# Cross-attention with adapter tokens, then a quantised ternary feed-forward with convolution

A Trainium2 kernel in raw Bass, and a series of changes to it. Each change is traced through the code, then its result is given.

The kernel handles 64 sequences in 16 groups of four. A trip of `run_groups` has 32 halves; in one trip every engine attends group g, projects group g + 1, finishes group g - 1 and runs the tail (halves 32 and up) of `finish` for group g - 2. `project` normalises, transposes and projects the inputs, `attend` runs the softmax with the last four tokens normalised apart, and `finish` runs the feed-forward through the four `GB` tiles, the `HT` tiles in `HP`, and `psF`, which is PSUM bank 7. The engines run separate instruction streams, and named semaphores with running targets from `g.count(per, k)` order writers and readers.

## The inputs

The reference program's inputs, by name, type and shape:

~~~text
x: float32 [64, 128, 256]
ctx_768: float32 [64, 128, 192]
L0_xattn_Wq: float32 [256, 1024]
L0_xattn_Wk: float32 [192, 1024]
L0_xattn_Wv: float32 [192, 1024]
L0_xattn_Wo: float32 [1024, 256]
L0_xattn_bo: float32 [256]
L0_xattn_q_down: float32 [256, 32]
L0_xattn_q_up: float32 [32, 1024]
L0_xattn_q_alpha: float32 [1]
L0_xattn_k_down: float32 [192, 32]
L0_xattn_k_up: float32 [32, 1024]
L0_xattn_k_alpha: float32 [1]
L0_xattn_v_down: float32 [192, 32]
L0_xattn_v_up: float32 [32, 1024]
L0_xattn_v_alpha: float32 [1]
L0_xattn_o_down: float32 [1024, 32]
L0_xattn_o_up: float32 [32, 256]
L0_xattn_o_alpha: float32 [1]
L0_xattn_Wk_ipa: float32 [192, 1024]
L0_xattn_Wv_ipa: float32 [192, 1024]
L0_ffn_w1: float32 [1024, 256]
L0_ffn_conv_w: float32 [1024, 1, 3]
L0_ffn_conv_b: float32 [1024]
L0_ffn_w2: float32 [256, 1024]
~~~

## The kernel

This version passes the check below. Parts that the changes do not touch are left out, as marked.

~~~python
from contextlib import ExitStack
import concourse.bass as bass
from concourse import mybir
F32 = mybir.dt.float32
F32R = mybir.dt.float32r
BF16 = mybir.dt.bfloat16
ALU = mybir.AluOpType
ACT = mybir.ActivationFunctionType
AX = mybir.AxisListType
P = 128
SEQS, TOK, DM = 64, 128, 256
CD = 192
CH = CD // 2
HEADS, DH = 16, 64
ID = HEADS * DH
RANK = 32
IPA = 4
ORG = TOK - IPA
HID = 1024
NB = 4
GROUPS = SEQS // NB
T = NB * TOK
PAIRS = HEADS // 2
QUADS = HEADS // 4
CHUNKS = QUADS * NB
HALVES = 2 * CHUNKS
CT = HID // P
LN_EPS = 1e-5
CLIP = 1e-5
MAGIC = 12582912.0
UNITS = 2 + 6 * QUADS
U_Q, U_K, U_V = (0, 3), (1, 4), (2, 5)
N_STATS, N_VAR, N_POW, N_NORM = 0, 3, 4, 6
N_XT = 8
N_CIN = 7
N_CSPLIT = 8
N_KI = 10
N_Q, N_K, N_V = (10, 14), (11, 15), (13, 16)
N_QUAD = (0, 8, 15, 23)
TERNARY = 5
TERNARY_SUM = TERNARY + 4
M_FIN = 2
M_SCALE = 1
EARLY_HALVES = N_XT + 2
M_X2 = (4, 7)
M_STATS = 7
M_POW, M_NORM = 9, 9
M_QT, M_BC1 = 13, 14
M_F1 = 15
M_TILE = (0, 1, 2, 4, 5, 6, 8, 9)
M_LAG = (1, 1, 2, 3, 3)
M_HOFF = 4
M_HMAX = M_F1 + M_TILE[-1] + M_HOFF
M_HT, M_BC2 = M_HMAX + 2, M_HMAX + 4
M_Q2 = M_HMAX + 5
M_F2 = (M_HMAX + 8, M_HMAX + 10)
M_COPY = M_Q2 + 2
Q2_DVE = CT - CT // 4
FINISH_HALVES = M_F2[1] + M_FIN + 1
class At:
    def __init__(self, off, reg=None, lo=None, hi=None):
        self.off, self.reg = off, reg
        self.lo, self.hi = (off, off) if reg is None else (lo, hi)
    def shift(self, k):
        return At(self.off + k, self.reg, self.lo + k, self.hi + k)
    def exists(self, first=0):
        return self.lo >= first and self.hi < GROUPS
    def count(self, per, k):
        return per * self.off + k if self.reg is None else self.reg * per + (per * self.off + k)
def chunk_at(g, s):
    return (g.shift(-1), s + CHUNKS) if s < 0 else (g, s)
def quad_at(n):
    return N_QUAD.index(n) if n in N_QUAD else None
def tile_at(n):
    return M_TILE.index(n) if n in M_TILE else -1
def need(eng, sem, value):
    if isinstance(value, int) and value <= 0:
        return
    eng.wait_ge(sem, value)
def run_groups(eng, steps):
    for g in (0, 1):
        for n in range(HALVES):
            steps(At(g), n)
    with eng.Fori(2, GROUPS - 1) as reg:
        for n in range(HALVES):
            steps(At(0, reg, 2, GROUPS - 2), n)
    for g in (GROUPS - 1, GROUPS, GROUPS + 1):
        for n in range(HALVES):
            steps(At(g), n)
def program(nc, x, ctxT, cipaT, Wq, Wk, Wv, Wo, bo, q_downT, q_up, k_downT, k_up, v_downT, v_up, o_downT, o_up,
            alphas, Wk_ipa, Wv_ipa, w1T, conv_w, conv_b, w2T, out):
    with ExitStack() as ctx:
        def sb(name, shape, dt=F32):
            return ctx.enter_context(nc.sbuf_tensor(name, shape, dt))
        def sem(name):
            return ctx.enter_context(nc.semaphore(name))
        WQ = [sb(f"WQ{i}", [P, 2, ID], F32R) for i in "hl"]
        WK = [sb(f"WK{i}", [P, ID], F32R) for i in "hl"]
        WKR = [sb(f"WKR{i}", [P, ID], F32R) for i in "hl"]
        WV = [sb(f"WV{i}", [P, ID], F32R) for i in "hl"]
        WVR = [sb(f"WVR{i}", [P, ID], F32R) for i in "hl"]
        WO = [sb(f"WO{i}", [P, PAIRS, DM], F32R) for i in "hl"]
        W1 = sb("W1", [P, 2, HID], BF16)
        W2 = sb("W2", [P, CT, DM], BF16)
        BO = sb("BO", [P, DM])
        CW = sb("CW", [P, CT, 3])
        CB = sb("CB", [P, CT])
        WD = sb("WD", [P, 2])
        IDF = sb("IDF", [P, P])
        IDB = sb("IDB", [P, P], BF16)
        ONES = sb("ONES", [P, 1])
        HALF = sb("HALF", [P, NB])
        XIN = sb("XIN", [P, NB, DM])
        CRAW = sb("CRAW", [P, T])
        RRAW = sb("RRAW", [P, T])
        KI = RRAW[:, 0:PAIRS * NB * IPA].rearrange("p (k n) -> p k n", k=PAIRS)
        XT = [sb(f"XT{i}", [P, 2, T], F32R) for i in "hl"]
        CTH = [sb(f"CT{i}", [P, T], F32R) for i in "hl"]
        CTR = sb("CTR", [P, T], F32R)
        QM = sb("QM", [P, PAIRS, 2, T])
        KT = sb("KT", [P, PAIRS, NB, TOK])
        V = sb("V", [P, NB, ID])
        SM = [sb(f"SM{i}", [P, 4, TOK]) for i in range(2)]
        PT = sb("PT", [P, 4, TOK])
        OT = [[sb(f"OT{i}{c}", [P, 2, TOK], F32R) for c in range(2)] for i in "hl"]
        OF = sb("OF", [P, 2, TOK])
        MX = [sb(f"MX{i}", [P, 8]) for i in range(2)]
        SU = [sb(f"SU{i}", [P, 8]) for i in range(2)]
        RC = [sb(f"RC{i}", [P, 8]) for i in range(2)]
        XRES = sb("XRES", [P, NB, DM])
        X2 = sb("X2", [P, NB, DM])
        Q1T = sb("Q1T", [P, 2, T], BF16)
        BC = sb("BC", [P, T])
        GBS = sb("GBS", [P, 4, NB, TOK])
        GB = [GBS[:, i] for i in range(4)]
        HP = sb("HP", [P, CT // 2, T, 2])
        BS = [sb(f"BS{i}", [P, NB, 6]) for i in range(2)]
        MV = [sb(f"MV{i}", [P, NB, 2]) for i in range(2)]
        VE = [sb(f"VE{i}", [P, NB]) for i in range(2)]
        RS = [sb(f"RS{i}", [P, NB]) for i in range(2)]
        AM = [sb(f"AM{i}", [P, NB]) for i in range(2)]
        AR = [sb(f"AR{i}", [P, NB]) for i in range(2)]
        AS = [sb(f"AS{i}", [P, NB]) for i in range(2)]
        AD = [sb(f"AD{i}", [P, NB]) for i in range(2)]
        SMALL = sb("SMALL", [P, 8])
        IDLE = sb("IDLE", [P, 2 + QUADS])
        HT = [HP[:, j // 2, :, j % 2] for j in range(CT)]
        h_flat = HP[:].rearrange("p k t i -> p (k t i)")
        h_rows = h_flat.rearrange("p (j t) -> p j t", j=CT)
        XN2 = h_rows[:, 6:8, :].rearrange("p a (b d) -> p (a b) d", d=DM)
        Q1 = h_rows[:, 5, :].bitcast(BF16).rearrange("p (b d) -> p b d", d=DM)
        Q2 = [h_rows[:, j, 0:T // 2].bitcast(BF16) for j in range(CT)]
        OUTT = h_rows[:, 0:NB, T // 2:T]
        HM = GB[1]
        PS = ctx.enter_context(nc.psum_tensor("PS", [P, 8, 512], F32))
        psS = PS[:, 0, :].rearrange("p (h k) -> p h k", h=4)
        psT = PS[:, 1, :].rearrange("p (h k) -> p h k", h=4)
        psO = PS[:, 2, 0:2 * TOK].rearrange("p (a k) -> p a k", a=2)
        psY = [PS[:, 3 + i, :].rearrange("p (b d) -> p b d", b=2) for i in range(2)]
        psU = [PS[:, 5 + i, :] for i in range(2)]
        psF = PS[:, 7, :]
        consts, ident = sem("consts"), sem("ident")
        small_in = [sem(f"small_in{i}") for i in range(3)]
# ... lines 164 to 185 left out
        xres_in, xres_done, x2_done = sem("xres_in"), sem("xres_done"), sem("x2_done")
        ln2_stats, ln2_mv, ln2_var, ln2_rstd, ln2_done = (sem(n) for n in ("ln2_stats", "ln2_mv", "ln2_var", "ln2_rstd", "ln2_done"))
        quant = [sem(f"quant{i}") for i in range(2)]
        q1_scaled, q1_done = sem("q1_scaled"), sem("q1_done")
        scale_done = sem("scale_done")
        q1t_full, q1t_done, bc_full, bc_done = (sem(n) for n in ("q1t_full", "q1t_done", "bc_full", "bc_done"))
        f1_full, g_done, t1_done, t2_done, t3_done, th_done, h_done = (
            sem(n) for n in ("f1_full", "g_done", "t1_done", "t2_done", "t3_done", "th_done", "h_done"))
        hm_done, ht_full = sem("hm_done"), sem("ht_full")
        q2_scaled = [sem(f"q2_scaled{i}") for i in range(2)]
        q2_done = sem("q2_done")
        copy_done = sem("copy_done")
        f2_full, fin_done = sem("f2_full"), sem("fin_done")
        out_done = sem("out_done")
        vipa_dram = nc.dram_tensor("v_ipa_rows", [SEQS * IPA, ID], F32, kind="Internal").ap()
        kipa_dram = nc.dram_tensor("k_ipa_columns", [GROUPS, P, PAIRS * NB * IPA], F32, kind="Internal").ap()
        qm_flat = QM[:].rearrange("p a b t -> p (a b t)")
        wq_raw = qm_flat[:, 0:2048].rearrange("p (k n) -> p k n", k=2)
        wk_raw, wkr_raw, wv_raw, wvr_raw = (qm_flat[:, 2048 + 1024 * i:3072 + 1024 * i] for i in range(4))
# ... lines 205 to 208 left out
        q_dn_t, k_dn_t, v_dn_t, o_up_t = (x2_flat[:, 256 * i:256 * i + 256] for i in range(4))
        wo_raw = GBS[:].rearrange("p i b t -> p (i b t)").rearrange("p (k n) -> p k n", k=PAIRS)
        v_flat = V[:].rearrange("p b n -> p (b n)")
        wki_raw, wkir_raw, wvi_raw, wvir_raw = (v_flat[:, 1024 * i:1024 * i + 1024] for i in range(4))
# ... lines 213 to 225 left out
        DU_O = len(du)
        DU_N = DU_O + 4
# ... lines 228 to 234 left out
        def _(sp):
            def seqs(t, g):
                v = t.rearrange("(g b) t d -> g t b d", b=NB)
                return v[g.off if g.reg is None else g.reg + g.off]
            def project(g, n):
                if n == 0:
                    need(sp, unit_full, g.count(UNITS, 2 - UNITS))
                    sp.dma_start(XIN[:], seqs(x, g)).then_inc(x_in, 16)
                if n == N_CIN:
                    need(sp, kipa_in, g.count(QUADS, 0))
                    i = g.off if g.reg is None else g.reg + g.off
                    sp.dma_start(CRAW[:], ctxT[i][0:P, :]).then_inc(c_in, 16)
                    sp.dma_start(RRAW[0:64, :], ctxT[i][P:CD, :]).then_inc(c_in, 16)
                    sp.dma_start(RRAW[64:128, :], ctxT[i][P:CD, :]).then_inc(c_in, 16)
                if n == N_KI:
                    sp.wait_ge(c_split, g.count(1, 1))
                    i = g.off if g.reg is None else g.reg + g.off
                    sp.dma_start(RRAW[:, 0:PAIRS * NB * IPA], kipa_dram[i]).then_inc(ki_in, 16)
                q = quad_at(n - N_K[0])
                if q is not None:
                    need(sp, o_full, g.count(CHUNKS, 4 * q + NB - CHUNKS))
                    rows_of = vipa_dram.rearrange("(g b j) n -> g j b n", b=NB, j=IPA)
                    i = g.off if g.reg is None else g.reg + g.off
                    sp.dma_start(V[ORG:TOK, :, 256 * q:256 * q + 256],
                                 rows_of[i][:, :, 256 * q:256 * q + 256]).then_inc(vipa_in[q], 16)
            def attend(g, n):
                if n == 12 and g.exists():
                    need(sp, x2_done, g.count(2, 0))
                    sp.dma_start(XRES[:], seqs(x, g)).then_inc(xres_in, 16)
            def finish(g, n):
                if n == FINISH_HALVES - 1:
                    sp.wait_ge(fin_done, g.count(2, 2))
                    sp.dma_start(seqs(out, g), OUTT).then_inc(out_done, 16)
# ... lines 268 to 286 left out
            def steps(g, n):
                attend(g, n)
                if g.exists():
                    project(g, n + HALVES)
                if g.shift(1).exists(1):
                    project(g.shift(1), n)
                if g.shift(-2).exists():
                    finish(g.shift(-2), n + HALVES)
                if g.shift(-1).exists():
                    finish(g.shift(-1), n)
# ... lines 297 to 299 left out
        def _(pe):
# ... lines 301 to 304 left out
            def project(g, n):
                if n == N_XT:
                    pe.wait_ge(ln1_done, g.count(1, 1))
                    for k in range(2):
                        bank = unit(g, k)
                        for b in range(NB):
                            m = pe.transpose(bank[:, TOK * b:TOK * b + TOK], XIN[:, b, P * k:P * k + P], IDF[:])
                        m.then_inc(unit_full, 1)
                for a in range(2):
                    q = quad_at(n - N_Q[a])
                    if q is not None:
                        tile = 2 * q + a
                        if tile == 0:
                            pe.wait_ge(unit_free[1], g.count(UNITS // 2, 1))
                        bank = unit(g, 2 + 6 * q + U_Q[a])
                        parts = [(w, xt, k) for k in range(2) for w, xt in ((0, 0), (0, 1), (1, 0))]
                        for i, (w, xt, k) in enumerate(parts):
                            m = mm(bank, WQ[w][:, k, P * tile:P * tile + P], XT[xt][:, k, :], start=(i == 0), stop=(i == 5))
                        m.then_inc(unit_full, 1)
                    q = quad_at(n - N_K[a])
                    if q is not None:
                        tile = slice(P * (2 * q + a), P * (2 * q + a) + P)
                        pe.wait_ge(c_split, g.count(1, 1))
                        bank = unit(g, 2 + 6 * q + U_K[a])
                        parts = [(WK[0], CTH[0]), (WK[0], CTH[1]), (WK[1], CTH[0]), (WKR[0], CTR), (WKR[1], CTR)]
                        for i, (w, c) in enumerate(parts):
                            m = mm(bank, w[:, tile], c[:], start=(i == 0), stop=(i == 4))
                        m.then_inc(unit_full, 1)
                    q = quad_at(n - N_V[a])
                    if q is not None:
                        bank = unit(g, 2 + 6 * q + U_V[a])
                        cols = slice(256 * q, 256 * q + 256)
                        parts = [(CTH[0], WV[0]), (CTH[1], WV[0]), (CTH[0], WV[1]), (CTR, WVR[0]), (CTR, WVR[1])]
                        for b in range(2):
                            tok = slice(TOK * (2 * a + b), TOK * (2 * a + b) + TOK)
                            for i, (c, w) in enumerate(parts):
                                m = mm(bank[:, 256 * b:256 * b + 256], c[:, tok], w[:, cols], start=(i == 0), stop=(i == 4))
                        m.then_inc(unit_full, 1)
# ... lines 343 to 391 left out
            def finish(g, n):
                if n == M_QT:
                    pe.wait_ge(q1_done, g.count(1, 1))
                    need(pe, fin_done, g.count(2, 0))
                    bank = psF.bitcast(BF16).rearrange("p (k b t) -> p k b t", k=2, b=NB)
                    for k in range(2):
                        for b in range(NB):
                            m = pe.transpose(bank[:, k, b, :], Q1[:, b, P * k:P * k + P], IDB[:])
                    m.then_inc(q1t_full, 1)
                if n == M_BC1:
                    pe.wait_ge(scale_done, g.count(2, 1))
                    pe.wait_ge(q1t_done, g.count(1, 1))
                    for b in range(NB):
                        m = mm(psF[:, TOK * b:TOK * b + TOK], AD[0][:, b:b + 1].broadcast_to([P, P]), IDF[:], start=True, stop=True)
                    m.then_inc(bc_full, 1)
                j = tile_at(n - M_F1)
                if 0 <= j < CT:
                    if j == 0:
                        pe.wait_ge(bc_done, g.count(2, 1))
                    else:
                        pe.wait_ge(g_done, g.count(CT, j))
                    for k in range(2):
                        m = mm(psF, W1[:, k, P * j:P * j + P], Q1T[:, k, :], start=(k == 0), stop=(k == 1))
                    m.then_inc(f1_full, 1)
                if n == M_HT:
                    pe.wait_ge(hm_done, g.count(NB, NB))
                    for b in range(NB):
                        m = pe.transpose(psF[:, TOK * b:TOK * b + TOK], HM[:, b, :], IDF[:])
                    m.then_inc(ht_full, 1)
                if n == M_BC2:
                    pe.wait_ge(scale_done, g.count(2, 2))
                    for b in range(NB):
                        m = mm(psF[:, TOK * b:TOK * b + TOK], AS[1][:, b:b + 1].broadcast_to([P, P]), IDF[:], start=True, stop=True)
                    m.then_inc(bc_full, 1)
                for c in range(2):
                    if n == M_F2[c]:
                        if c == 0:
                            pe.wait_ge(q2_done, g.count(CT, CT))
                        else:
                            pe.wait_ge(fin_done, g.count(2, 1))
                        for b in range(2):
                            tok = slice(TOK * (2 * c + b), TOK * (2 * c + b) + TOK)
                            for j in range(CT):
                                m = mm(psF[:, DM * b:DM * b + DM], Q2[j][:, tok], W2[:, j, :], start=(j == 0), stop=(j == CT - 1))
                        m.then_inc(f2_full, 1)
# ... lines 437 to 478 left out
            def ternary(g, n):
                if g.off == 0 and n == TERNARY_SUM:
                    pe.wait_ge(wsum, 2)
                    mm(psF[:, 0:2], ONES[:].broadcast_to([P, P]), SMALL[:, 4:6], start=True, stop=True).then_inc(wsum_all, 1)
                if g.off == 1 and n == 0:
                    pe.wait_ge(wscale, 4)
            def steps(g, n):
                if n % 2 == 0:
                    p_v(g, n // 2)
                    transpose_p(g, n // 2)
                    scores(g, n // 2)
                    project_out(g, n // 2)
                if g.reg is None:
                    ternary(g, n)
                if g.exists():
                    project(g, n + HALVES)
                if g.shift(1).exists(1):
                    project(g.shift(1), n)
                if g.shift(-2).exists():
                    finish(g.shift(-2), n + HALVES)
                if g.shift(-1).exists():
                    finish(g.shift(-1), n)
            run_groups(pe, steps)
        @block.scalar
        def _(act):
            def project(g, n):
                if n == N_CSPLIT:
                    act.wait_ge(c_in, g.count(48, 48))
                    need(act, unit_full, g.count(UNITS, 0))
                    act.activation(CTH[0][:], CRAW[:], ACT.Identity)
                    act.activation(CTR[:], RRAW[:], ACT.Identity).then_inc(c_high, 1)
                if n == N_XT:
                    for k in range(2):
                        act.wait_ge(unit_full, g.count(UNITS, k + 1))
                        act.activation(XT[0][:, k, :], psU[k], ACT.Identity).then_inc(xt_high, 1)
                for a in range(2):
                    q = quad_at(n - N_Q[a] - 1)
                    if q is not None:
                        u = 2 + 6 * q + U_Q[a]
                        act.wait_ge(unit_full, g.count(UNITS, u + 1))
                        act.activation(QM[0:64, 2 * q + a, 0, :], psU[u % 2][0:64, :], ACT.Identity)
                        act.activation(QM[64:128, 2 * q + a, 1, :], psU[u % 2][64:128, :], ACT.Identity).then_inc(unit_free[u % 2], 1)
                    q = quad_at(n - N_K[a] - 1)
                    if q is not None:
                        u = 2 + 6 * q + U_K[a]
                        act.wait_ge(unit_full, g.count(UNITS, u + 1))
                        act.activation(KT[:, 2 * q + a, :, 0:ORG], psU[u % 2].rearrange("p (b t) -> p b t", b=NB)[:, :, 0:ORG],
                                       ACT.Identity).then_inc(unit_free[u % 2], 1)
                q = quad_at(n - N_V[1] - 1)
                if q is not None:
                    u = 2 + 6 * q + U_V[1]
                    act.wait_ge(unit_full, g.count(UNITS, u + 1))
                    act.activation(V[0:ORG, 2:4, 256 * q:256 * q + 256],
                                   psU[u % 2][0:ORG, :].rearrange("p (b n) -> p b n", b=2), ACT.Identity).then_inc(unit_free[u % 2], 1)
            def transposed_copy(g, s):
                gc, c = chunk_at(g, s - 2)
                if gc.exists():
                    act.wait_ge(t_full, gc.count(CHUNKS, c + 1))
                    act.activation(PT[:], psT, ACT.Identity).then_inc(pt_done, 1)
            def output_copies(g, s):
                gc, c = chunk_at(g, s - 3)
                if gc.exists():
                    act.wait_ge(o_full, gc.count(CHUNKS, c + 1))
                    act.activation(OT[0][c % 2][:], psO, ACT.Identity)
                    need(act, ot_done, gc.count(CHUNKS, c))
                    act.activation(OF[:], psO, ACT.Identity).then_inc(ot_high, 1)
            def exponentials(g, s):
                if g.exists():
# ... lines 547 to 550 left out
                    m.then_inc(s_used, 1)
                    act.activation(SM[s % 2][:, :, ORG:TOK], SM[s % 2][:, :, ORG:TOK], ACT.Exp).then_inc(exp_done, 1)
            def finish(g, n):
                if n == M_QT + 1:
                    act.wait_ge(q1t_full, g.count(1, 1))
                    act.activation(Q1T[:].rearrange("p k t -> p (k t)"), psF.bitcast(BF16), ACT.Identity).then_inc(q1t_done, 1)
                if n == M_COPY:
                    act.wait_ge(q2_done, g.count(CT, NB))
                    act.activation(OUTT, X2[:], ACT.Identity).then_inc(copy_done, 1)
                for c, m in enumerate((M_BC1 + 1, M_BC2 + 1)):
                    if n == m:
                        act.wait_ge(bc_full, g.count(2, c + 1))
                        if c == 0:
                            need(act, q2_done, g.count(CT, 0))
                        else:
                            act.wait_ge(g_done, g.count(CT, CT))
                        act.activation(BC[:], psF, ACT.Identity).then_inc(bc_done, 1)
                j = tile_at(n - M_F1 - M_LAG[0])
                if 0 <= j < CT:
                    act.wait_ge(g_done, g.count(CT, j + 1))
                    if j < NB:
                        need(act, out_done, g.count(16, 0))
                    act.activation(HT[j].rearrange("p (b t) -> p b t", b=NB), GB[j % 4], ACT.Identity,
                                   bias=CB[:, j:j + 1], scale=CW[:, j, 1:2]).then_inc(t1_done, 1)
                j = tile_at(n - M_F1 - M_LAG[3])
                if 0 <= j < CT:
                    act.wait_ge(t3_done, g.count(CT, j + 1))
                    act.activation(GB[j % 4], HT[j].rearrange("p (b t) -> p b t", b=NB), ACT.Tanh,
                                   scale=0.5).then_inc(th_done, 1)
            for t, src in ((SMALL[:, 0:4], alphas.broadcast_to([P, 4])), (q_dn_t[0:RANK, :], q_downT), (q_up_t[0:RANK, :], q_up)):
# ... lines 581 to 590 left out
            def high_part(i):
                raw, high, _, factor = splits[i]
                act.wait_ge(du_used, du_of_split[i])
                act.activation(high, raw, ACT.Identity, scale=factor).then_inc(w_high, 1)
            for i in range(6):
                high_part(i)
            for i in range(12):
                act.wait_ge(kv_full, i + 1)
                bank = PS[:, i % 3, :]
                if i < PAIRS:
                    act.activation(ki_all[:, :, i, :], bank[:, 0:256].rearrange("p (g n) -> p g n", g=GROUPS), ACT.Identity).then_inc(kv_used, 1)
                else:
                    a, c = divmod(i - PAIRS, 2)
                    act.activation(vi_t[:, a, 512 * c:512 * c + 512], bank, ACT.Identity).then_inc(kv_used, 1)
            for i in range(6, len(splits)):
                high_part(i)
# ... lines 607 to 611 left out
            def steps(g, n):
                if n % 2 == 0:
                    output_copies(g, n // 2)
                    transposed_copy(g, n // 2)
                if g.exists():
                    project(g, n + HALVES)
                if g.shift(1).exists(1):
                    project(g.shift(1), n)
                if g.shift(-2).exists():
                    finish(g.shift(-2), n + HALVES)
                if g.shift(-1).exists():
                    finish(g.shift(-1), n)
                if n % 2 == 0:
                    exponentials(g, n // 2)
            run_groups(act, steps)
        @block.vector
        def _(dve):
# ... lines 629 to 638 left out
            def normalise(i, dst, src):
                for b in range(NB):
                    m = dve.tensor_scalar(dst[:, b, :], src[:, b, :], MV[i][:, b, 0:1], RS[i][:, b:b + 1],
                                          ALU.subtract, ALU.mult)
                return m
            def scales(g, i, clip, levels, worth):
                step = lambda k: dve.wait_ge(quant[i], g.count(3, k))
                step(1)
                dve.tensor_scalar(AM[i][:], AR[i][:], clip, None, ALU.max).then_inc(quant[i], 1)
                step(2)
                dve.tensor_scalar(AD[i][:], AM[i][:], worth, WD[:, i:i + 1], ALU.mult, ALU.mult)
                dve.reciprocal(AR[i][:], AM[i][:]).then_inc(quant[i], 1)
                step(3)
                dve.tensor_scalar(AS[i][:], AR[i][:], levels, None, ALU.mult).then_inc(scale_done, 1)
            def project(g, n):
                if n in (N_STATS, N_STATS + 1):
                    if n == N_STATS:
                        dve.wait_ge(x_in, g.count(16, 16))
                    for b in range(2 * (n - N_STATS), 2 * (n - N_STATS) + 2):
                        m = dve.bn_stats(BS[0][:, b, :], XIN[:, b, :])
                    if n == N_STATS + 1:
                        m.then_inc(ln1_stats, 1)
                if n == N_VAR:
                    variance(g, 0, ln1_stats, ln1_mv, ln1_var)
                if n == N_NORM:
                    dve.wait_ge(ln1_rstd, g.count(1, 1))
                    normalise(0, XIN, XIN).then_inc(ln1_done, 1)
                if n == N_CSPLIT:
                    dve.wait_ge(c_high, g.count(1, 1))
                    dve.tensor_tensor(CTH[1][:], CRAW[:], CTH[0][:].bitcast(F32), ALU.subtract)
                    dve.tensor_tensor(CTR[64:128, :], RRAW[64:128, :], CTR[64:128, :].bitcast(F32), ALU.subtract).then_inc(c_split, 1)
                if n == N_XT + 1:
                    for k in range(2):
                        dve.wait_ge(xt_high, g.count(2, k + 1))
                        dve.tensor_tensor(XT[1][:, k, :], psU[k], XT[0][:, k, :].bitcast(F32), ALU.subtract).then_inc(unit_free[k], 1)
                q = quad_at(n - N_V[0] - 1)
                if q is not None:
                    u = 2 + 6 * q + U_V[0]
                    dve.wait_ge(unit_full, g.count(UNITS, u + 1))
                    dve.tensor_copy(V[0:ORG, 0:2, 256 * q:256 * q + 256],
                                    psU[u % 2][0:ORG, :].rearrange("p (b n) -> p b n", b=2)).then_inc(unit_free[u % 2], 1)
            def attend(g, s):
                gc, c = chunk_at(g, s - 1)
                if gc.exists():
                    dve.wait_ge(exp_done, gc.count(CHUNKS, c + 1))
                    dve.tensor_reduce(SU[c % 2][:, 4:8], SM[c % 2][:, :, ORG:TOK], AX.X, ALU.add).then_inc(sum_done, 1)
                    dve.wait_ge(sum_done, gc.count(CHUNKS, c + 1))
                    dve.reciprocal(RC[c % 2][:], SU[c % 2][:]).then_inc(rec_done, 1)
                if g.exists():
                    dve.wait_ge(s_full, g.count(CHUNKS, s + 1))
                    dve.tensor_reduce(MX[s % 2][:, 4:8], psS[:, :, ORG:TOK], AX.X, ALU.max, negate=True).then_inc(max_done, 1)
                    dve.tensor_reduce(MX[s % 2][:, 0:4], psS[:, :, 0:ORG], AX.X, ALU.max, negate=True)
                    dve.wait_ge(max_done, g.count(CHUNKS, s + 1))
                    dve.tensor_tensor(SM[s % 2][:, :, ORG:TOK], psS[:, :, ORG:TOK],
                                      MX[s % 2][:, 4:8].unsqueeze(2).broadcast_to([P, 4, IPA]), ALU.add).then_inc(sub_done, 1)
            def finish(g, n):
# ... lines 695 to 716 left out
                if n == M_NORM:
                    dve.wait_ge(ln2_rstd, g.count(1, 1))
                    normalise(1, XN2, X2).then_inc(ln2_done, 1)
                    dve.wait_ge(ln2_done, g.count(1, 1))
                    dve.tensor_reduce(AR[0][:], XN2, AX.X, ALU.max, apply_absolute_value=True).then_inc(quant[0], 1)
                if n == M_NORM + M_SCALE:
                    need(dve, h_done, g.count(CT, 0))
# ... lines 724 to 728 left out
                    dve.wait_ge(q1_scaled, g.count(1, 1))
                    dve.tensor_scalar(Q1, XN2, MAGIC, None, ALU.subtract).then_inc(q1_done, 1)
                j = tile_at(n - M_F1 - M_LAG[2])
                if 0 <= j < CT:
                    dve.wait_ge(t2_done, g.count(CT, j + 1))
                    y = HT[j].rearrange("p (b t) -> p b t", b=NB)
                    dve.scalar_tensor_tensor(out=y[:, :, 0:TOK - 1], in0=GB[j % 4][:, :, 1:TOK], scalar=CW[:, j, 2:3],
                                              in1=y[:, :, 0:TOK - 1], op0=ALU.mult, op1=ALU.add).then_inc(t3_done, 1)
                j = tile_at(n - M_F1 - M_LAG[1])
                if 0 <= j < CT:
                    dve.wait_ge(t1_done, g.count(CT, j + 1))
                    y = HT[j].rearrange("p (b t) -> p b t", b=NB)
                    dve.scalar_tensor_tensor(out=y[:, :, 1:TOK], in0=GB[j % 4][:, :, 0:TOK - 1], scalar=CW[:, j, 0:1],
                                             in1=y[:, :, 1:TOK], op0=ALU.mult, op1=ALU.add).then_inc(t2_done, 1)
                j = tile_at(n - M_F1)
                if 0 <= j < CT:
                    dve.wait_ge(f1_full, g.count(CT, j + 1))
                    if j == 0:
                        dve.wait_ge(bc_done, g.count(2, 1))
                    if j >= 4:
                        dve.wait_ge(h_done, g.count(CT, j - 3))
                    dve.tensor_tensor(GB[j % 4].rearrange("p b t -> p (b t)"), psF, BC[:], ALU.mult).then_inc(g_done, 1)
                j = tile_at(n - M_F1 - M_LAG[4])
                if 0 <= j < CT:
                    dve.wait_ge(th_done, g.count(CT, j + 1))
                    y = HT[j].rearrange("p (b t) -> p b t", b=NB)
                    dve.scalar_tensor_tensor(out=y, in0=GB[j % 4], scalar=1.0, in1=y, op0=ALU.add, op1=ALU.mult).then_inc(h_done, 1)
                if n in (M_HMAX, M_HMAX + 1):
                    if n == M_HMAX:
                        dve.wait_ge(h_done, g.count(CT, CT))
                    for b in range(2 * (n - M_HMAX), 2 * (n - M_HMAX) + 2):
                        dve.tensor_reduce(HM[:, b, :], HP[:, :, TOK * b:TOK * b + TOK, :].rearrange("p k t i -> p t k i"), AX.XY, ALU.max,
                                          apply_absolute_value=True).then_inc(hm_done, 1)
                if n == M_HT:
                    dve.wait_ge(ht_full, g.count(1, 1))
                    dve.tensor_reduce(AR[1][:], psF.rearrange("p (b c) -> p b c", b=NB), AX.X, ALU.max).then_inc(quant[1], 1)
                    scales(g, 1, 2 * CLIP, 127.0, 1.0 / 254.0)
                for j in range(CT):
                    if n == M_Q2 + j // 4 and j % 4 < 3:
                        dve.wait_ge(bc_done, g.count(2, 2))
                        if j >= 4:
                            dve.wait_ge(q2_done, g.count(CT, j - 3))
                        dve.tensor_tensor(GB[j % 4].rearrange("p b t -> p (b t)"), HT[j], BC[:], ALU.mult).then_inc(q2_scaled[0], 1)
                for j in range(CT):
                    if n == M_Q2 + j // 4:
                        if j % 4 == 0:
                            dve.wait_ge(q2_scaled[0], g.count(Q2_DVE, 3 * (j // 4) + 2))
                        if j % 4 == 2:
                            dve.wait_ge(q2_scaled[0], g.count(Q2_DVE, 3 * (j // 4) + 3))
                            dve.wait_ge(q2_scaled[1], g.count(CT - Q2_DVE, j // 4 + 1))
                        dve.tensor_scalar(Q2[j], GB[j % 4].rearrange("p b t -> p (b t)"), MAGIC, MAGIC,
                                          ALU.add, ALU.subtract).then_inc(q2_done, 1)
            for n in range(EARLY_HALVES):
                project(At(0), n)
            dve.wait_ge(small_in[0], 3 * 16)
            dve.tensor_scalar(SMALL[:, 0:4], SMALL[:, 0:4], 1.0 / RANK, None, ALU.mult).then_inc(wq_steps, 1)
            dve.wait_ge(wq_steps, 1)
            dve.wait_ge(w_in[0], 16)
            low = 0
            def low_part(i):
                raw, high, lo_, factor = splits[i]
                dve.wait_ge(w_high, i + 1)
                dve.scalar_tensor_tensor(out=lo_, in0=raw, scalar=factor, in1=high.bitcast(F32),
                                         op0=ALU.mult, op1=ALU.subtract).then_inc(w_low, 1)
            for i in range(DU_N):
                dve.wait_ge(du_full, i + 1)
# ... lines 795 to 807 left out
                dve.scalar_tensor_tensor(out=raw, in0=bank, scalar=SMALL[:, k:k + 1], in1=raw,
                                         op0=ALU.mult, op1=ALU.add).then_inc(du_used, 1)
                while low < 6 and du_of_split[low] + 3 <= i:
                    low_part(low)
# ... lines 812 to 821 left out
            def ternary_scale():
                dve.wait_ge(wsum_all, 1)
                dve.tensor_scalar(WD[:], psF[:, 0:2], 1.0 / (HID * DM), CLIP, ALU.mult, ALU.max).then_inc(wscale, 1)
                dve.wait_ge(wscale, 1)
                dve.reciprocal(SMALL[:, 6:8], WD[:]).then_inc(wscale, 1)
            def ternary_round(i):
                dve.wait_ge(wscale, 2)
                dve.tensor_scalar(raws[i][0], raws[i][0], SMALL[:, 6 + i:7 + i], MAGIC, ALU.mult, ALU.add).then_inc(wq_steps, 1)
            def ternary_min(i):
                dve.wait_ge(wq_steps, 2 + i)
# ... lines 832 to 847 left out
            def steps(g, n):
                if n % 2 == 0:
                    attend(g, n // 2)
                if g.reg is None and g.off == 0:
                    ternary(n)
                if g.shift(-2).exists():
                    finish(g.shift(-2), n + HALVES)
                if g.exists():
                    project(g, n + HALVES)
                if g.shift(1).exists(1):
                    project(g.shift(1), n)
                if g.shift(-1).exists():
                    finish(g.shift(-1), n)
            run_groups(dve, steps)
        @block.gpsimd
        def _(pool):
# ... lines 864 to 873 left out
            def project(g, n):
                if n == N_POW:
                    pool.wait_ge(ln1_var, g.count(1, 1))
                    pool.tensor_tensor(RS[0][:], VE[0][:], HALF[:], ALU.pow).then_inc(ln1_rstd, 1)
                q = quad_at(n - N_V[0])
                if q is not None:
                    pool.wait_ge(ki_in, g.count(16, 16))
                    need(pool, s_full, g.count(CHUNKS, 4 * q + NB - CHUNKS))
                    carrier(g, q)
                    for a in range(2 * q, 2 * q + 2):
                        m = pool.tensor_copy(KT[:, a, :, ORG:TOK], KI[:, a, :].rearrange("p (b j) -> p b j", b=NB))
                    m.then_inc(kipa_in, 1)
            def attend(g, n):
                s, half = divmod(n, 2)
                gc, c = chunk_at(g, s - 1)
                if half == 0 and gc.exists():
                    pool.wait_ge(rec_done, gc.count(CHUNKS, c + 1))
                    for i, part in enumerate((SM[c % 2][:, :, 0:ORG], SM[c % 2][:, :, ORG:TOK])):
                        shape = [P, 4, (ORG, IPA)[i]]
                        m = pool.tensor_tensor(part, part, RC[c % 2][:, 4 * i:4 * i + 4].unsqueeze(2).broadcast_to(shape), ALU.mult)
                    m.then_inc(p_done, 1)
            def finish(g, n):
                if n == M_POW:
                    pool.wait_ge(ln2_var, g.count(1, 1))
                    pool.tensor_tensor(RS[1][:], VE[1][:], HALF[:], ALU.pow).then_inc(ln2_rstd, 1)
                for j in range(CT):
                    if n == M_Q2 + j // 4 and j % 4 == 3:
                        pool.wait_ge(bc_done, g.count(2, 2))
                        if j >= 4:
                            pool.wait_ge(q2_done, g.count(CT, j - 3))
                        pool.tensor_tensor(GB[j % 4].rearrange("p b t -> p (b t)"), HT[j], BC[:], ALU.mult).then_inc(q2_scaled[1], 1)
            for n in range(EARLY_HALVES):
                project(At(0), n)
            pool.wait_ge(w_low, 6)
            pool.wait_ge(du_used, DU_O)
            pool.memset(QM[0:64, :, 1, :], 0.0).then_inc(zeroed, 1)
            pool.wait_ge(zeroed, 1)
            pool.memset(QM[64:128, :, 0, :], 0.0).then_inc(zeroed, 1)
            pool.wait_ge(zeroed, 2)
            pool.wait_ge(du_used, DU_N)
            for n in range(EARLY_HALVES, HALVES):
                project(At(0), n)
            def attend_low(g, n):
                s, half = divmod(n, 2)
                gc, c = chunk_at(g, s - 3)
                if half == 1 and gc.exists():
                    pool.wait_ge(ot_high, gc.count(CHUNKS, c + 1))
                    pool.tensor_tensor(OT[1][c % 2][:], OF[:], OT[0][c % 2][:].bitcast(F32),
                                       ALU.subtract).then_inc(ot_done, 1)
            def residual(g, n):
                if n in (16, 18, 20, 22) and g.exists():
                    b = (n - 16) // 2
                    pool.wait_ge(xres_in, g.count(16, 16))
                    pool.tensor_tensor(XRES[:, b, :], XRES[:, b, :], BO[:], ALU.add).then_inc(xres_done, 1)
            def steps(g, n):
                if g.exists():
                    project(g, n + HALVES)
                if g.shift(-2).exists():
                    finish(g.shift(-2), n + HALVES)
                if g.shift(1).exists(1):
                    project(g.shift(1), n)
                if g.shift(-1).exists():
                    finish(g.shift(-1), n)
                residual(g, n)
                attend(g, n)
                attend_low(g, n)
            run_groups(pool, steps)
def kernel(**inputs):
    import numpy as np
    import concourse.bacc as bacc
    from concourse.bass_utils import run_bass_kernel_spmd
    a = {k: np.asarray(v) for k, v in inputs.items()}
    w = {k.removeprefix("L0_xattn_").removeprefix("L0_ffn_"): v for k, v in a.items()}
    ctx = w["ctx_768"]
    arrays = {
        "x": w["x"],
        "ctxT": ctx.reshape(GROUPS, NB, TOK, CD).transpose(0, 3, 1, 2).reshape(GROUPS, CD, T),
        "cipaT": ctx[:, ORG:, :].transpose(2, 0, 1).reshape(CD, SEQS * IPA),
        "Wq": w["Wq"], "Wk": w["Wk"], "Wv": w["Wv"], "Wo": w["Wo"], "bo": w["bo"].reshape(1, DM),
        "q_downT": w["q_down"].T, "q_up": w["q_up"], "k_downT": w["k_down"].T, "k_up": w["k_up"],
        "v_downT": w["v_down"].T, "v_up": w["v_up"], "o_downT": w["o_down"].T, "o_up": w["o_up"],
# ... lines 955 to 960 left out
    for name, v in arrays.items():
        v = np.ascontiguousarray(v)
        feeds[f"in_{name}"] = v
        args.append(nc.dram_tensor(f"in_{name}", v.shape, mybir.dt.from_np(v.dtype), kind="ExternalInput").ap())
    args.append(nc.dram_tensor("out_y", (SEQS, TOK, DM), F32, kind="ExternalOutput").ap())
# ... lines 966 to 969 left out
~~~

## The check

Each version is built for the chip and then run in the instruction-level simulator with its race detector on. The run must end, and the outputs must be finite and agree with the reference within bounds. A version can fail by a data race (a PSUM bank conflict among them), a semaphore race, a deadlock, NaN or inf, wrong values, a read of memory that it has not written, or a refusal by the build. The simulator fills memory that was never written with NaN and refuses most reads of bytes that still belong to an earlier tile.

## Change 1, to the kernel above

~~~diff
--- before.py
+++ after.py
@@ -33,8 +33,8 @@
 N_STATS, N_VAR, N_POW, N_NORM = 0, 3, 4, 6
 N_XT = 8
 N_CIN = 7
-N_CSPLIT = 8
-N_KI = 10
+N_CSPLIT = (9, 10)
+N_KI = 11
 N_Q, N_K, N_V = (10, 14), (11, 15), (13, 16)
 N_QUAD = (0, 8, 15, 23)
 TERNARY = 5
@@ -53,7 +53,7 @@
 M_HMAX = M_F1 + M_TILE[-1] + M_HOFF
 M_HT, M_BC2 = M_HMAX + 2, M_HMAX + 4
 M_Q2 = M_HMAX + 5
-M_F2 = (M_HMAX + 8, M_HMAX + 10)
+M_F2 = (M_HMAX + 9, M_HMAX + 11)
 M_COPY = M_Q2 + 2
 Q2_DVE = CT - CT // 4
 FINISH_HALVES = M_F2[1] + M_FIN + 1
@@ -147,8 +147,9 @@
         HT = [HP[:, j // 2, :, j % 2] for j in range(CT)]
         h_flat = HP[:].rearrange("p k t i -> p (k t i)")
         h_rows = h_flat.rearrange("p (j t) -> p j t", j=CT)
-        XN2 = h_rows[:, 6:8, :].rearrange("p a (b d) -> p (a b) d", d=DM)
-        Q1 = h_rows[:, 5, :].bitcast(BF16).rearrange("p (b d) -> p b d", d=DM)
+        gb_flat = GBS[:].rearrange("p i b t -> p (i b t)")
+        XN2 = gb_flat[:, 2 * T:4 * T].rearrange("p (b d) -> p b d", d=DM)
+        Q1 = gb_flat[:, T:2 * T].bitcast(BF16).rearrange("p (b d) -> p b d", d=DM)
         Q2 = [h_rows[:, j, 0:T // 2].bitcast(BF16) for j in range(CT)]
         OUTT = h_rows[:, 0:NB, T // 2:T]
         HM = GB[1]
@@ -502,12 +503,12 @@
         @block.scalar
         def _(act):
             def project(g, n):
-                if n == N_CSPLIT:
+                if n == N_CSPLIT[0]:
                     act.wait_ge(c_in, g.count(48, 48))
                     need(act, unit_full, g.count(UNITS, 0))
                     act.activation(CTH[0][:], CRAW[:], ACT.Identity)
                     act.activation(CTR[:], RRAW[:], ACT.Identity).then_inc(c_high, 1)
-                if n == N_XT:
+                if n == N_XT + 1:
                     for k in range(2):
                         act.wait_ge(unit_full, g.count(UNITS, k + 1))
                         act.activation(XT[0][:, k, :], psU[k], ACT.Identity).then_inc(xt_high, 1)
@@ -663,7 +664,7 @@
                 if n == N_NORM:
                     dve.wait_ge(ln1_rstd, g.count(1, 1))
                     normalise(0, XIN, XIN).then_inc(ln1_done, 1)
-                if n == N_CSPLIT:
+                if n == N_CSPLIT[1]:
                     dve.wait_ge(c_high, g.count(1, 1))
                     dve.tensor_tensor(CTH[1][:], CRAW[:], CTH[0][:].bitcast(F32), ALU.subtract)
                     dve.tensor_tensor(CTR[64:128, :], RRAW[64:128, :], CTR[64:128, :].bitcast(F32), ALU.subtract).then_inc(c_split, 1)
@@ -744,7 +745,7 @@
                 if 0 <= j < CT:
                     dve.wait_ge(f1_full, g.count(CT, j + 1))
                     if j == 0:
-                        dve.wait_ge(bc_done, g.count(2, 1))
+                        dve.wait_ge(bc_done, g.count(1, 1))
                     if j >= 4:
                         dve.wait_ge(h_done, g.count(CT, j - 3))
                     dve.tensor_tensor(GB[j % 4].rearrange("p b t -> p (b t)"), psF, BC[:], ALU.mult).then_inc(g_done, 1)
@@ -926,6 +927,8 @@
                     pool.wait_ge(xres_in, g.count(16, 16))
                     pool.tensor_tensor(XRES[:, b, :], XRES[:, b, :], BO[:], ALU.add).then_inc(xres_done, 1)
             def steps(g, n):
+                attend(g, n)
+                attend_low(g, n)
                 if g.exists():
                     project(g, n + HALVES)
                 if g.shift(-2).exists():
@@ -935,8 +938,6 @@
                 if g.shift(-1).exists():
                     finish(g.shift(-1), n)
                 residual(g, n)
-                attend(g, n)
-                attend_low(g, n)
             run_groups(pool, steps)
 def kernel(**inputs):
     import numpy as np
~~~

This change delays the context split, the `XT[0]` copies, the `N_KI` load and `M_F2`, moves `XN2` and `Q1` into `GBS`, lowers vector's `bc_done` target and puts gpsimd's `attend` calls first. Two things are to be checked: whether the `GBS` slices holding `XN2` and `Q1` have no other live use meanwhile, and whether vector's first `GB` multiply is ordered after its group's first `BC` write.

`GBS` holds `GB[0]` to `GB[3]`, 512 floats each. `Q1` now lies in `GB[1]`, `XN2` in `GB[2]` and `GB[3]`. The previous group last uses them at `M_Q2`, its halves 33 and 34, which are halves 1 and 2 of this trip. There vector waits on both `q2_scaled` semaphores before rounding tiles 6 and 7, so gpsimd's tile 7 has landed too. `normalise(1, XN2, X2)` follows at half 9 on vector, behind its wait for `ln2_rstd`. This group's tiles 1, 2 and 3 overwrite the slices at halves 16, 17 and 19, after vector's `f1_full` waits. The tensor engine issues the tile 0 matmul only after waiting for `q1t_done`, scalar's copy of the transposed `Q1`. The slices are free in between.

Scalar raises `bc_done` twice per group, so group k's first `BC` write is increment 2k + 1, while vector's target is k + 1. In front of that wait stands `dve.wait_ge(f1_full, g.count(CT, j + 1))`. The tile 0 matmul that satisfies it is issued behind `pe.wait_ge(bc_done, g.count(2, 1))`, which is 2k + 1. The multiply therefore follows its group's first `BC` write. The delayed steps keep their waits (among them `unit_full`, `c_split` and `c_high`), and the `rec_done` that gpsimd's `attend` awaits comes from vector's `attend`, which vector runs at the start of the same half.

Verdict: it passes the check.

Result: the version passed the check.

## Change 2, on top of change 1

~~~diff
--- before.py
+++ after.py
@@ -55,7 +55,7 @@
 M_Q2 = M_HMAX + 5
 M_F2 = (M_HMAX + 9, M_HMAX + 11)
 M_COPY = M_Q2 + 2
-Q2_DVE = CT - CT // 4
+Q2_PLACE = (0, 0, 1, 1)
 FINISH_HALVES = M_F2[1] + M_FIN + 1
 class At:
     def __init__(self, off, reg=None, lo=None, hi=None):
@@ -193,7 +193,7 @@
         f1_full, g_done, t1_done, t2_done, t3_done, th_done, h_done = (
             sem(n) for n in ("f1_full", "g_done", "t1_done", "t2_done", "t3_done", "th_done", "h_done"))
         hm_done, ht_full = sem("hm_done"), sem("ht_full")
-        q2_scaled = [sem(f"q2_scaled{i}") for i in range(2)]
+        q2_scaled = sem("q2_scaled")
         q2_done = sem("q2_done")
         copy_done = sem("copy_done")
         f2_full, fin_done = sem("f2_full"), sem("fin_done")
@@ -408,7 +408,7 @@
                 j = tile_at(n - M_F1)
                 if 0 <= j < CT:
                     if j == 0:
-                        pe.wait_ge(bc_done, g.count(2, 1))
+                        pe.wait_ge(bc_done, g.count(1, 1))
                     else:
                         pe.wait_ge(g_done, g.count(CT, j))
                     for k in range(2):
@@ -558,14 +558,10 @@
                 if n == M_COPY:
                     act.wait_ge(q2_done, g.count(CT, NB))
                     act.activation(OUTT, X2[:], ACT.Identity).then_inc(copy_done, 1)
-                for c, m in enumerate((M_BC1 + 1, M_BC2 + 1)):
-                    if n == m:
-                        act.wait_ge(bc_full, g.count(2, c + 1))
-                        if c == 0:
-                            need(act, q2_done, g.count(CT, 0))
-                        else:
-                            act.wait_ge(g_done, g.count(CT, CT))
-                        act.activation(BC[:], psF, ACT.Identity).then_inc(bc_done, 1)
+                if n == M_BC1 + 1:
+                    act.wait_ge(bc_full, g.count(2, 1))
+                    need(act, g_done, g.count(CT, 0))
+                    act.activation(BC[:], psF, ACT.Identity).then_inc(bc_done, 1)
                 j = tile_at(n - M_F1 - M_LAG[0])
                 if 0 <= j < CT:
                     act.wait_ge(g_done, g.count(CT, j + 1))
@@ -764,19 +760,15 @@
                     dve.wait_ge(ht_full, g.count(1, 1))
                     dve.tensor_reduce(AR[1][:], psF.rearrange("p (b c) -> p b c", b=NB), AX.X, ALU.max).then_inc(quant[1], 1)
                     scales(g, 1, 2 * CLIP, 127.0, 1.0 / 254.0)
-                for j in range(CT):
-                    if n == M_Q2 + j // 4 and j % 4 < 3:
-                        dve.wait_ge(bc_done, g.count(2, 2))
-                        if j >= 4:
-                            dve.wait_ge(q2_done, g.count(CT, j - 3))
-                        dve.tensor_tensor(GB[j % 4].rearrange("p b t -> p (b t)"), HT[j], BC[:], ALU.mult).then_inc(q2_scaled[0], 1)
-                for j in range(CT):
-                    if n == M_Q2 + j // 4:
-                        if j % 4 == 0:
-                            dve.wait_ge(q2_scaled[0], g.count(Q2_DVE, 3 * (j // 4) + 2))
-                        if j % 4 == 2:
-                            dve.wait_ge(q2_scaled[0], g.count(Q2_DVE, 3 * (j // 4) + 3))
-                            dve.wait_ge(q2_scaled[1], g.count(CT - Q2_DVE, j // 4 + 1))
+                pairs = [k for k in range(CT // 2) if n == M_Q2 + Q2_PLACE[k]]
+                for j in (2 * k + i for k in pairs for i in range(2)):
+                    dve.wait_ge(bc_full, g.count(2, 2))
+                    if j >= 4:
+                        dve.wait_ge(q2_done, g.count(CT, j - 3))
+                    dve.tensor_tensor(GB[j % 4].rearrange("p b t -> p (b t)"), HT[j], psF, ALU.mult).then_inc(q2_scaled, 1)
+                for k in pairs:
+                    dve.wait_ge(q2_scaled, g.count(CT, 2 * k + 2))
+                    for j in range(2 * k, 2 * k + 2):
                         dve.tensor_scalar(Q2[j], GB[j % 4].rearrange("p b t -> p (b t)"), MAGIC, MAGIC,
                                           ALU.add, ALU.subtract).then_inc(q2_done, 1)
             for n in range(EARLY_HALVES):
@@ -897,12 +889,6 @@
                 if n == M_POW:
                     pool.wait_ge(ln2_var, g.count(1, 1))
                     pool.tensor_tensor(RS[1][:], VE[1][:], HALF[:], ALU.pow).then_inc(ln2_rstd, 1)
-                for j in range(CT):
-                    if n == M_Q2 + j // 4 and j % 4 == 3:
-                        pool.wait_ge(bc_done, g.count(2, 2))
-                        if j >= 4:
-                            pool.wait_ge(q2_done, g.count(CT, j - 3))
-                        pool.tensor_tensor(GB[j % 4].rearrange("p b t -> p (b t)"), HT[j], BC[:], ALU.mult).then_inc(q2_scaled[1], 1)
             for n in range(EARLY_HALVES):
                 project(At(0), n)
             pool.wait_ge(w_low, 6)
~~~

This change drops the second `BC` copy, has vector scale all `HT` tiles straight from `psF` in pairs under one `q2_scaled`, and counts `bc_done` once per group. Two things are to be checked: whether `psF` holds the second broadcast until the last of these multiplies has read it, and whether each `Q2[j]` write lands only after every `HT` tile sharing its bytes of `HP` has been read.

The second broadcast is written to `psF` at `M_BC2`, half 32. Vector waits for it with `dve.wait_ge(bc_full, g.count(2, 2))` and multiplies tiles 0 to 3 at half 33 and tiles 4 to 7 at half 34. The same group's next `psF` write is `M_F2[0]`, half 37, behind `pe.wait_ge(q2_done, g.count(CT, CT))`; the next group's `M_QT` comes later, at half 13 of that trip. The eighth `q2_done` belongs to `Q2[7]`, issued after the `q2_scaled` wait for 2 * 3 + 2 = 8 multiplies. All eight have read `psF` by then.

`HT[2k]` and `HT[2k+1]` interleave over floats 1024k to 1024k + 1023 of `HP`. `Q2[2k]` covers the 256 floats from 1024k and `Q2[2k+1]` the 256 from 1024k + 512, so each touches only its own pair. Vector raises `q2_scaled` in tile order, and `dve.wait_ge(q2_scaled, g.count(CT, 2 * k + 2))` means that both tiles of pair k have been read.

With one `bc_done` per group, group k's copy is increment k + 1, the target on the tensor engine and on vector.

Verdict: it passes the check.

Result: the version passed the check.

## Change 3, to the kernel above

~~~diff
--- before.py
+++ after.py
@@ -744,7 +744,7 @@
                 if 0 <= j < CT:
                     dve.wait_ge(f1_full, g.count(CT, j + 1))
                     if j == 0:
-                        dve.wait_ge(bc_done, g.count(2, 1))
+                        dve.wait_ge(bc_done, g.count(1, 1))
                     if j >= 4:
                         dve.wait_ge(h_done, g.count(CT, j - 3))
                     dve.tensor_tensor(GB[j % 4].rearrange("p b t -> p (b t)"), psF, BC[:], ALU.mult).then_inc(g_done, 1)
~~~

This change sets the `bc_done` target of vector's first `GB` multiply in each group to `g.count(1, 1)` in place of `g.count(2, 1)`. Two things are to be checked: whether that multiply is ordered after its own group's first `BC` write through the `f1_full` wait before it, and whether the new target is reached in every group, given how often scalar increments `bc_done`.

In vector's tile 0 step the line `dve.wait_ge(f1_full, g.count(CT, j + 1))` stands before the changed one and asks for 8k + 1 in group k. That increment sits on the tile 0 matmul, which the tensor engine issues after `pe.wait_ge(bc_done, g.count(2, 1))`, a target of 2k + 1. Scalar makes group k - 1's second copy at half 1 of a trip (its half 33) and group k's first copy at half 15 of the same trip, so increment 2k + 1 is group k's first `BC` write. Passing `f1_full` implies that this write is complete.

Scalar raises `bc_done` in both rounds of `for c, m in enumerate((M_BC1 + 1, M_BC2 + 1))`, twice per group. The new target k + 1 never exceeds 2k + 1, and it equals it only in group 0. Since `bc_done` already stands at 2k + 1 when vector gets there, the wait is met in every group. The second copy waits for `g_done` 8k + 8, so `BC` keeps the first broadcast through all eight multiplies.

Verdict: it passes the check.

Result: the version passed the check.

## Change 4, on top of change 1

~~~diff
--- before.py
+++ after.py
@@ -745,7 +745,7 @@
                 if 0 <= j < CT:
                     dve.wait_ge(f1_full, g.count(CT, j + 1))
                     if j == 0:
-                        dve.wait_ge(bc_done, g.count(1, 1))
+                        dve.wait_ge(bc_done, g.count(2, 1))
                     if j >= 4:
                         dve.wait_ge(h_done, g.count(CT, j - 3))
                     dve.tensor_tensor(GB[j % 4].rearrange("p b t -> p (b t)"), psF, BC[:], ALU.mult).then_inc(g_done, 1)
~~~

This change sets the `bc_done` target of vector's first `GB` multiply in each group to `g.count(2, 1)` in place of `g.count(1, 1)`. Two things are to be checked: whether scalar's `bc_done` increments reach that target in every group before anything depends on this multiply, and whether `BC` holds the group's first broadcast throughout the multiplies that read it.

Scalar's copies in `for c, m in enumerate((M_BC1 + 1, M_BC2 + 1))` each carry one `bc_done`, two per group. Group k - 1's second copy falls at half 1 of the trip and group k's first at half 15, so the latter is increment 2k + 1, exactly the target `g.count(2, 1)`. That copy's own waits are for `bc_full` 2k + 1 and `q2_done` 8k, and neither comes from group k's multiplies. The tensor engine also asks for 2k + 1 before the tile 0 matmul whose `f1_full` vector awaits first, so the count is present when vector reaches its own wait. No circle arises.

The next writer of `BC` is scalar's second copy at half 33, behind `act.wait_ge(g_done, g.count(CT, CT))`, which is 8k + 8. Each of the eight `GB` multiplies raises `g_done` once, when it completes and has read `BC`. The count is reached only after the last of them, so `BC` holds the first broadcast through every multiply that needs it.

Verdict: it passes the check.

Result: the version passed the check.

## Change 5, on top of change 2

~~~diff
--- before.py
+++ after.py
@@ -741,7 +741,7 @@
                 if 0 <= j < CT:
                     dve.wait_ge(f1_full, g.count(CT, j + 1))
                     if j == 0:
-                        dve.wait_ge(bc_done, g.count(1, 1))
+                        dve.wait_ge(bc_done, g.count(2, 1))
                     if j >= 4:
                         dve.wait_ge(h_done, g.count(CT, j - 3))
                     dve.tensor_tensor(GB[j % 4].rearrange("p b t -> p (b t)"), psF, BC[:], ALU.mult).then_inc(g_done, 1)
~~~

This change sets the `bc_done` target of vector's first `GB` multiply in each group to `g.count(2, 1)` in place of `g.count(1, 1)`. Two things are to be checked: whether scalar increments `bc_done` often enough to reach that target in every group, and whether scalar's next `BC` write is held back until the group's multiplies have read `BC`.

The version it starts from has a single `BC` copy per group, under `if n == M_BC1 + 1:`, with one `bc_done` increment. Group k's copy is therefore increment k + 1, while vector now asks for 2k + 1. Group 0 asks for 1 and has 1. Group 1 asks for 3, and the copies of groups 0 and 1 have given 2. The third increment can come only from group 2's copy.

That copy is guarded by `need(act, g_done, g.count(CT, 0))`, 16 for group 2, so `BC` is never overwritten before group 1's eight multiplies have read it. This guard is sound, and it also closes a circle.

Vector stands at group 1's tile 0 multiply, so `g_done` stays at group 0's 8. On scalar, group 1's tile 0 step at half 16 needs 9 through `act.wait_ge(g_done, g.count(CT, j + 1))`, and group 2's copy, needing 16, is issued behind it. Vector waits for scalar's third `bc_done`, and scalar waits for vector's ninth `g_done`. Neither can move.

Verdict: it deadlocks.

Result: the version deadlocked.

~~~text
DeadlockException: Deadlock detected!
simulate(): machine quiescent with 16 timeline(s) still parked — deadlock:
  Core 0: DVE waits for ACT, ACT waits for DVE.
  The program has branches, so an instruction said to be still to come may never run.
  Core 0: DVE is stuck at I-5355 (TensorTensor, kernel.py:747): bc_done (Sem171) is 2 and must be >= 3. ACT I-3988 (A
~~~

## Change 6, on top of change 4

~~~diff
--- before.py
+++ after.py
@@ -408,7 +408,7 @@
                 j = tile_at(n - M_F1)
                 if 0 <= j < CT:
                     if j == 0:
-                        pe.wait_ge(bc_done, g.count(2, 1))
+                        pe.wait_ge(bc_done, g.count(1, 1))
                     else:
                         pe.wait_ge(g_done, g.count(CT, j))
                     for k in range(2):
~~~

This change sets the `bc_done` target before the tensor engine's first `W1` matmul of each group to `g.count(1, 1)` in place of `g.count(2, 1)`. Two things are to be checked: whether `Q1T` is complete before that matmul reads it, and whether that matmul writes `psF` only after scalar has copied the same group's first broadcast from `psF` into `BC`.

Scalar writes `Q1T` at `M_QT + 1` and raises `q1t_done`. At `M_BC1`, half 14, the tensor engine passes `pe.wait_ge(q1t_done, g.count(1, 1))`, and its tile 0 matmul comes after that, at half 15. `Q1T` is complete when it is read.

At `M_BC1` the tensor engine also writes the broadcast into `psF`, bank 7, which scalar copies into `BC`. Scalar raises `bc_done` twice per group. Group 0's target of 1 is its own first copy. Group 1's target is 2, but its own first copy is increment 3. Increment 2 is group 0's second copy, long present: group 0's `M_F2[0]` waited for `q2_done` 8, whose steps waited for `bc_done` 2.

Group 1's matmul is thus free to write all of `psF` while `act.activation(BC[:], psF, ACT.Identity)` still reads it or has not begun. Vector's own wait for 3 guards `BC`, not `psF`. The Trainium skill's page "PSUM — Partial Sum Buffer" counts a TensorE write meeting a ScalarE read in one bank and quadrant as a collision that can corrupt the read.

Verdict: it fails with a data race.

Result: the version failed with a data race.

~~~text
PsumBankConflict: PSUM bank conflict (core 0): Activation READ(PS) and the earlier PE WRITE(PS) both use PSUM bank 7, partitions 0-31, and nothing orders them: the earlier instruction is PE instruction #1371 and engine Activation is only synchronized with PE instructions through #1364. Two engines may not access one 2048-byte PSUM bank within the same 32-partition quadrant at the same time, reads included and whether or not their bytes overlap (here partitions 0-127 on PE and 0-127 on Activation): the bank is one single-ported RAM per partition and the hardware does not arbitrate. On trn2 the NEFF runs to completion and NRT reports TRAINIUM_NC_ERROR_TYPE_PSUM_COLLISION (NRT_EXEC_COMPLETED_WITH_ERR, code 1004), a colliding read can return corrupted data and a colliding Activation or DVE write is mostly dropped; measured for every pairing of a PE write, an Activation read or write and a DVE read or write in one block, clean across quadrants and across banks. Order the two with a semaphore wait, or put them on different banks. (neuron-cc's scheduler fences such pairs, in a pass concourse does not run; Tile serializes the accesses to each PSUM bank.)
[cut]
~~~
